# A change to a kernel

A Trainium2 kernel in raw Bass. Each change is traced through the code before it is run; then its result is given, and at the end why.

## The inputs

From the reference program:

~~~python
kernel_name = 'mk_gnn_preln_d2_gnn_r8_32d1f5'
~~~

The reference program's inputs, by name, type and shape:

~~~text
x: float32 [12500, 128]
src: int32 [200000]
dst: int32 [200000]
edge_type_4: int32 [200000]
edge_weight: float32 [200000]
L0_gnn_W1: float32 [4, 128, 128]
L0_gnn_root1: float32 [128, 128]
L0_gnn_b1: float32 [128]
L0_gnn_W2: float32 [4, 128, 128]
L0_gnn_root2: float32 [128, 128]
L0_gnn_b2: float32 [128]
L1_gnn_W: float32 [128, 128]
L1_gnn_b: float32 [128]
~~~

## The kernel

This version passes the check below. Parts that the changes do not touch are left out, as marked.

~~~python
import concourse.bass as bass
from concourse import mybir
from contextlib import ExitStack
P = 128
CG = 4
UG = 4
UC = CG * UG
RING = 4
# ... lines 9 to 14 stand in the diff
    fp32, bf16, i32 = mybir.dt.float32, mybir.dt.bfloat16, mybir.dt.int32
    ALU, ACT, AX = mybir.AluOpType, mybir.ActivationFunctionType, mybir.AxisListType.X
    REDUCE_MAX = bass.bass_isa.ReduceOp.max
    N, D = x.shape
    E = src.shape[0]
    R = W1.shape[0]
    RD = R * D
    NT = -(-N // P)
    last_rows = N - (NT - 1) * P
    ACC = max(NT * P, N + W)
    C = -(-E // P)
    tail_edges = E - (C - 1) * P
    NG = -(-C // CG)
    NU = -(-NG // UG)
    NI = -(-NU // RING)
    last_units = NU - (NI - 1) * RING
    last_chunks = C - (NU - 1) * UC
# ... lines 32 to 46 stand in the diff
        def sb(name, shape, dt=fp32):
            return ctx.enter_context(nc.sbuf_tensor(name, shape, dt))
        def sem(name):
            return ctx.enter_context(nc.semaphore(name))
        acc = sb("acc", [P, ACC])
        src_col, code_col = sb("src_col", [P, C], i32), sb("code_col", [P, C], i32)
        key_col, rel, key0 = sb("key_col", [P, C]), sb("rel", [P, C]), sb("key0", [P, C])
        type_col = sb("type_col", [P, C], bf16)
        w_col, sw_col = sb("w_col", [P, C]), sb("sw_col", [P, C])
        base_f = sb("base_f", [P, NG])
        base_i = sb("base_i", [1, NG], i32)
        first_node = sb("first_node", [P, NU * UG])
        idx = sb("idx", [P, NSLOT], i32)
        rows = sb("rows", [P, NSLOT, D])
        win = sb("win", [P, WIN])
        wide = win[:, 0:2 * UC * RW].rearrange("p (a c w) -> p a c w", a=2, w=RW)
        window = win[:, 0:NSLOT * W].rearrange("p (s w) -> p s w", w=W)
        gwindow = win[:, 0:RD]
# ... lines 65 to 71 stand in the diff
        gagg = st[:, 0, :]
        first_f = st[:, 1, 0:P]
        W1s, W2s = sb("W1s", [P, R, D]), sb("W2s", [P, R, D])
        W3s, W3T = sb("W3s", [P, D]), sb("W3T", [P, D])
        root1s, root2s = sb("root1s", [P, D]), sb("root2s", [P, D])
        b1s, b2s = sb("b1s", [P, 1]), sb("b2s", [P, 1])
        b3z, b3row = sb("b3z", [P, D]), sb("b3row", [P, D])
        ident = sb("ident", [P, P])
        zeros = sb("zeros", [P, P])
# ... lines 81 to 89 stand in the diff
        small = sb("small", [1, 4])
        flag = sb("flag", [1, 1], i32)
        gtmp = sb("gtmp", [P, 6])
        bank = [ctx.enter_context(nc.psum_tensor(f"bank{k}", [P, 512], fp32)) for k in range(8)]
        list_ps, first_ps, base_ps, w3_ps, ext_ps, extg_ps = bank[4:8], bank[3], bank[4], bank[5], bank[6], bank[7]
        half_ps, mix_ps, wide_ps, own0_ps, turn_ps = bank[0:4], bank[4], bank[5], bank[6], bank[7]
        own_ps = turn_ps[:, P:2 * P]
        agg_ps, fin_ps = bank[0:4], bank[4:6]
        s_first, s_first_f, s_first_t = sem("s_first"), sem("s_first_f"), sem("s_first_t")
        s_list = [sem(f"s_list{k}") for k in range(4)]
        s_weights = sem("s_weights")
        s_const, s_const_d = sem("s_const"), sem("s_const_d")
        s_cast_a, s_cast_d = sem("s_cast_a"), sem("s_cast_d")
        s_turned = sem("s_turned")
        s_copied_d, s_copied_a = sem("s_copied_d"), sem("s_copied_a")
        s_base, s_base_c = sem("s_base"), sem("s_base_c")
        s_ext, s_ext_t, s_ext_b, s_extg = sem("s_ext"), sem("s_ext_t"), sem("s_ext_b"), sem("s_extg")
        s_flag = sem("s_flag")
        s_w3, s_w3c = sem("s_w3"), sem("s_w3c")
        s_clear = sem("s_clear")
        s_step = sem("s_step")
        s_hold = sem("s_hold")
# ... lines 112 to 124 stand in the diff
            sem(n) for n in ("s_gs", "s_gwindow", "s_gagg", "s_gagg_sb", "s_gmix", "s_gacc"))
        def wait(eng, s, v):
            if isinstance(v, int) and v <= 0:
                return
            eng.wait_ge(s, v)
        def hold(eng):
            eng.sem_inc(s_hold)
        def first(b, n):
            return isinstance(b, int) and b < n
        def units(eng, unit, whole=True):
            def body(i, n):
                for v in range(n):
                    unit(i, v)
            if whole:
                body(0, RING)
            with eng.Fori(1, NI - 2) as i:
                body(i, RING)
            body(NI - 2, RING)
            body(NI - 1, last_units)
# ... lines 144 to 149 left out
        def fours(eng, tile):
            for v in range(XR):
                tile(v, v, 0)
            with eng.Fori(1, NT // XR) as i:
                for v in range(XR):
                    tile(i * XR + v, v, i)
            for v in range(NT % XR):
                tile(NT // XR * XR + v, v, NT // XR)
        def groups_of(u):
            return range(UG) if not isinstance(u, int) else range(min(UG, NG - u * UG))
        def chunks_of(u):
            return UC if not isinstance(u, int) else min(UC, C - u * UC)
        def group_chunks(u, q):
            return CG if not isinstance(u, int) else min(CG, C - (u * UG + q) * CG)
        def columns(t, n=1):
            return acc[:, bass.ds(t * P, n * P)]
        def row_base(r, slot):
            v, k = divmod(slot, UC)
            last = v < last_units - 1 or (v == last_units - 1 and k < last_chunks)
# ... lines 169 to 184 stand in the diff
            weights = ((W1s[:, :, :], W1.rearrange("r f o -> f r o")), (root1s[:, :], root1),
                       (b1s[:, :], b1.rearrange("(p a) -> p a", a=1)), (W3s[:, :], W3),
                       (b3z[0:1, :], b3.rearrange("(p a) -> p a", p=1)),
                       (W2s[:, :, :], W2.rearrange("r f o -> f r o")), (root2s[:, :], root2),
                       (b2s[:, :], b2.rearrange("(p a) -> p a", a=1)))
# ... lines 190 to 201 stand in the diff
                    tile1_out(i * XR + v, v, True)
            for t in range(whole * XR, NT):
                tile1_out(t, t % XR, t < NT - XR)
            def tile2_out(t, s, i):
                eng.wait_ge(s_fin_a, t + (NT + 1))
                eng.dma_start(table2[bass.ds(t * P, P), :], st[:, s, 0:D]).then_inc(s_stored[s], 16)
                eng.wait_ge(s_fin_d, t + 1)
                eng.dma_start(x2[bass.ds(t * P, P), :], st[:, s, D:2 * D]).then_inc(s_stored[s], 16)
            tiles(eng, tile2_out)
            def load_x2(t, s):
                eng.dma_start(x_rows[:, s, :], x2[bass.ds(t * P, P), :]).then_inc(s_load[s], 16)
# ... lines 213 to 216 left out
            def tile_out(t, s, more):
                eng.wait_ge(s_fin_d, t + (NT + 1))
                n = last_rows if isinstance(t, int) and t == NT - 1 else P
                eng.dma_start(out[bass.ds(t * P, n), :], st[0:n, s, 0:D]).then_inc(s_stored[s], 16)
# ... lines 221 to 225 left out
            for t in range(NT - 2, NT):
# ... lines 227 to 233 stand in the diff
            eng.affine_select(out=ident[:, :], in_=ident[:, :], compare_op=ALU.not_equal, fill=1.0,
                              base=0, pattern=[[-1, P]], channel_multiplier=1).then_inc(s_const, 1)
            eng.iota(iota[:, :], [[1, RD]], base=0, channel_multiplier=0,
# ... lines 237 to 269 stand in the diff
            with eng.Else():
                for k in range(NSLOT):
                    eng.wait_ge(s_row[k], 16)
# ... lines 273 to 279 stand in the diff
                eng.dma_start(to[:, 0:full].rearrange("p (t e) -> p t e", e=P),
# ... lines 281 to 285 left out
                              arr[(C - 1) * P:E].rearrange("(p e) -> p e", p=1)).then_inc(s_list[a], 16)
# ... lines 287 to 292 stand in the diff
                part = lists[a][0:C - full, full:full + P]
                eng.activation(part, part.bitcast(i32), ACT.Copy).then_inc(s_cast_a, 1)
            def copy_lists(a):
                for t in range(MB):
# ... lines 297 to 299 left out
                    eng.activation((type_col if a == 0 else w_col)[:, t * 512:t * 512 + w], list_ps[n % 4][:, 0:w],
# ... lines 301 to 316 stand in the diff
                eng.activation(hT[:, s, :], turn_ps[:, 0:P], ACT.Copy).then_inc(s_hT, 1)
            def prep(r, t, s):
                wait(eng, s_fin, t + (r * NT - 1))
                hold(eng)
                if r == 0:
                    eng.activation(tile_T[:, s, :], columns(t), ACT.Relu, bias=b1s[:, 0:1]).then_inc(s_prep, 1)
                else:
                    eng.activation(tile_T[:, s, :], columns(t), ACT.Copy).then_inc(s_prep, 1)
            def finish0(t, s, n):
# ... lines 326 to 329 left out
                hold(eng)
                eng.activation(columns(t), own_ps, ACT.Identity, bias=b2s[:, 0:1]).then_inc(s_own_sb, 1)
            def finish1(t, s, n, events):
                root_of_var(t + events, s, 1)
                eng.wait_ge(s_shift, t + (events + 1))
                eng.wait_ge(s_stored[s], n * 32 + stored_by(1, 0))
                normalise(st[:, s, 0:D], fin_ps[s][:, 0:D], s, 0).then_inc(s_fin_a, 1)
            def first_round():
# ... lines 338 to 341 left out
                                   half_ps[v % 2 * 2 + h][:, 0:w * RW], ACT.Copy).then_inc(s_sums, 1)
# ... lines 343 to 352 stand in the diff
                            sums_out(u - 1, v - 1, q, 2)
# ... lines 354 to 365 stand in the diff
                            eng.wait_ge(s_own0_add, u - 1)
                            prep(0, u - 2, v % 2)
                units(eng, unit)
                sums_out(NU - 1, NU - 1, 0, 2)
                sums_out(NU - 1, NU - 1, 1, NG - (NU - 1) * UG - 2)
                finish0(NT - 3, (NT - 3) % 2, (NT - 3) // 2)
                eng.wait_ge(s_acc, NG)
# ... lines 373 to 377 left out
            def fast(r):
# ... lines 379 to 385 stand in the diff
                units(eng, unit)
# ... lines 387 to 399 stand in the diff
                            eng.activation(gagg, agg_ps[0][:, :], ACT.Copy).then_inc(s_gagg_sb, 1)
                eng.wait_ge(s_gacc, (r + 1) * C * NT)
# ... lines 402 to 417 stand in the diff
                fast(1)
                fast(2)
# ... lines 420 to 426 stand in the diff
            eng.transpose(first_ps[:, 0:P], first_f, ident[:, :]).then_inc(s_first_t, 1)
# ... lines 428 to 431 left out
            for n in range(4 * MB):
# ... lines 433 to 437 left out
                for t in range(4 * t4, min(4 * t4 + 4, CT)):
                    k = min(P, C - t * P)
                    ins = eng.transpose(list_ps[n % 4][:, (t % 4) * P:(t % 4) * P + k], lists[a][0:k, t * P:(t + 1) * P],
                                        ident[0:k, 0:k])
                ins.then_inc(s_turned, 1)
            eng.wait_ge(s_const_d, N_CONST_D)
            eng.wait_ge(*copied(4 * MB - 4))
            eng.wait_ge(s_copied_d, 2 * MB)
            eng.matmul(base_ps[:, 0:NG], row0[:, :], key_col[:, 0:C:CG], start=True, stop=True).then_inc(s_base, 1)
            eng.wait_ge(*copied(4 * MB - 3))
            eng.wait_ge(s_weights, 16 * N_WEIGHTS)
            eng.transpose(w3_ps[:, 0:P], W3s[:, :], ident[:, :])
            eng.matmul(w3_ps[:, P:P + D], row0[:, :], b3z[:, :], start=True, stop=True).then_inc(s_w3, 1)
            eng.wait_ge(s_copied_a, 2 * MB)
            eng.wait_ge(s_ext, 1)
            eng.transpose(ext_ps[0:5, 0:P], ext[:, :], ident[:, :]).then_inc(s_ext_t, 1)
            eng.wait_ge(s_ext_b, 1)
            eng.matmul(extg_ps[:, 0:5], extb[:, :], ident[0:5, 0:5], start=True, stop=True).then_inc(s_ext_t, 1)
            eng.wait_ge(s_base_c, 1)
            eng.wait_ge(s_w3c, 1)
            eng.wait_ge(s_flag, 1)
            narrow = eng.value_load(flag[0:1, 0:1], min_val=0, max_val=1)
            def mix(rhs, w):
# ... lines 461 to 469 stand in the diff
                eng.matmul(own0_ps[:, 0:P], root1s[:, :], hT[:, s, :], start=True, stop=True).then_inc(s_own0, 1)
            def finish0(t, s, x_slot):
# ... lines 472 to 477 left out
                eng.matmul(own_ps, x_rows[:, x_slot, :], ident[:, :], start=False, stop=True).then_inc(s_own, 1)
            def finish(r, t, s):
                eng.wait_ge(s_prep, t + (r * NT + 1))
                if r == 1 and first(t, 2):
                    eng.wait_ge(s_fin_a, NT)
                    eng.wait_ge(s_acc, NG)
                elif r == 1:
                    eng.wait_ge(s_fin_a, t + (NT - 1))
                elif first(t, 2):
                    eng.wait_ge(s_fin_a, 2 * NT)
                wait(eng, s_fin_d, t + ((r - 1) * NT - 1))
                if r == 1:
                    eng.transpose(fin_ps[s][:, 0:D], tile_T[:, s, :], ident[:, :]).then_inc(s_fin, 1)
                else:
                    eng.matmul(fin_ps[s][:, 0:D], tile_T[:, s, :], W3T[:, :], start=True, stop=True).then_inc(s_fin, 1)
            def first_round():
                def mix_unit(u, v, w):
                    eng.wait_ge(s_sums, u * 2 + 2)
                    wait(eng, s_acc, u * UG)
                    mix(lambda k: sums[:, v % 2, 0:w, k * W:(k + 1) * W], w * W).then_inc(s_mix, 1)
                def unit(i, v):
                    u = i * RING + v
                    for q in range(UG):
                        h = q // 2
                        if q in groups_of(u):
                            n = group_chunks(u, q)
                            g = u * UG + q
# ... lines 505 to 518 stand in the diff
                    if not first(u, 2):
                        finish0(u - 2, v % 2, (v - 2) % XR)
                units(eng, unit)
                mix_unit(NU - 1, NU - 1, NG - (NU - 1) * UG)
                for t in range(NT - 2, NT):
                    finish0(t, t % 2, t % XR)
            def fast(r):
                def unit(i, v):
                    u = i * RING + v
                    eng.wait_ge(s_window, u + ((r - 1) * NU + 1))
                    if not first(u, RING) or r > 1:
                        eng.wait_ge(s_acc, u * UG + (r * NG - (RING - 1) * UG) if not first(u, RING) else r * NG)
                    for q in groups_of(u):
                        n = group_chunks(u, q)
                        for k in range(n):
                            slot = v * UC + q * CG + k
                            eng.wait_ge(s_row[slot], i * 16 + (row_base(r, slot) + 16))
                            ins = eng.matmul(agg_ps[v][:, q * W:(q + 1) * W], rows[:, slot, :], window[:, slot, :],
                                             start=(k == 0), stop=(k == n - 1))
                    ins.then_inc(s_agg, 1)
                    if not first(u, 2):
# ... lines 540 to 542 left out
                units(eng, unit)
                for t in range(NT - 2, NT):
# ... lines 545 to 554 stand in the diff
                        eng.wait_ge(s_gwindow, event)
                        if r == 0:
                            eng.matmul(agg_ps[0][:, :], rows[:, 0, :], gwindow, start=True, stop=True).then_inc(s_gagg, 1)
                            eng.wait_ge(s_gagg_sb, event)
                            mix(lambda k: gagg[:, k * P:(k + 1) * P], P).then_inc(s_gmix, 1)
                        else:
# ... lines 561 to 568 stand in the diff
                        finish(r, t, v)
                eng.wait_ge(s_gacc, (r + 1) * C * NT)
                (fours if r == 0 else tiles)(eng, tile)
            with eng.If(narrow == 1):
                first_round()
                fast(1)
                fast(2)
# ... lines 576 to 582 stand in the diff
                steps[0] += 1
                ins.then_inc(s_step, 1)
# ... lines 585 to 589 left out
            eng.memset(eps[:, :], LN_EPS).then_inc(s_const_d, 1)
            eng.memset(zeros[:, :], 0.0).then_inc(s_const_d, 1)
            eng.memset(row0[0:1, :], 1.0).then_inc(s_const_d, 1)
# ... lines 593 to 598 stand in the diff
            eng.tensor_copy(part, part.bitcast(i32)).then_inc(s_cast_d, 1)
            for t in range(MB):
                w = min(512, C - t * 512)
                lo = t * 512
                eng.wait_ge(s_turned, MB + t + 1)
                eng.wait_ge(s_copied_a, t + 1)
                eng.tensor_copy(src_col[:, lo:lo + w], list_ps[(MB + t) % 4][:, 0:w])
                eng.scalar_tensor_tensor(out=code_col[:, lo:lo + w], in0=list_ps[(MB + t) % 4][:, 0:w], scalar=float(R),
                                         in1=type_col[:, lo:lo + w], op0=ALU.mult, op1=ALU.add).then_inc(s_copied_d, 1)
# ... lines 608 to 616 left out
            eng.tensor_copy(base_i[0:1, :], base_ps[0:1, 0:NG])
            link(eng.tensor_copy(base_f[:, :], base_ps[:, 0:NG]))
            eng.sem_inc(s_base_c)
            eng.wait_ge(s_copied_d, 2 * MB)
            gf = C // CG
            cf = gf * CG
            eng.wait_ge(s_const, 4)
            link(eng.tensor_tensor(first_node[:, 0:NG], base_f[:, :], first_node[:, 0:NG], ALU.subtract))
            eng.tensor_reduce(ext[:, 4:5], first_node[:, 0:NG], axis=AX, op=ALU.min)
            link(eng.tensor_tensor(
                rel[:, 0:cf].rearrange("p (g j) -> p g j", j=CG), key_col[:, 0:cf].rearrange("p (g j) -> p g j", j=CG),
                base_f[:, 0:gf].unsqueeze(2).to_broadcast([P, gf, CG]), ALU.subtract))
# ... lines 629 to 632 left out
            eng.tensor_scalar(ext[:, 4:5], ext[:, 4:5], -1.0, None, ALU.mult)
            link(eng.tensor_scalar(ext[:, 1:4:2], ext[:, 1:4:2], -1.0, None, ALU.mult))
            eng.sem_inc(s_ext)
            link(eng.scalar_tensor_tensor(out=key0[:, :], in0=type_col[:, :], scalar=float(W), in1=rel[:, :],
                                          op0=ALU.mult, op1=ALU.add))
# ... lines 638 to 648 left out
            link(eng.reciprocal(wscale[:, :], wscale[:, :]))
            link(eng.tensor_scalar(sw_col[:, :], w_col[:, :], extg[:, 3:4], wscale[:, 0:1], ALU.add, ALU.mult))
            link(eng.tensor_scalar(small[:, 0:1], extg[0:1, 0:1], float(W), None, ALU.is_lt))
            link(eng.tensor_scalar(small[:, 1:2], extg[0:1, 1:2], 0.0, None, ALU.is_le))
            link(eng.tensor_scalar(small[:, 3:4], extg[0:1, 4:5], float(P), None, ALU.is_le))
# ... lines 654 to 680 stand in the diff
                wait(eng, s_acc, g + r * NG)
# ... lines 682 to 686 left out
            def finish1(t, s, n, events):
                eng.wait_ge(s_fin, t + (NT + 1))
                mean_and_var(t + events, s, [fin_ps[s][:, 0:D]])
                eng.wait_ge(s_stored[s], n * 32 + stored_by(1, 0))
                eng.tensor_tensor(st[:, s, D:2 * D], fin_ps[s][:, 0:D], b3row[:, :], ALU.add).then_inc(s_fin_d, 1)
                eng.tensor_copy(columns(t), zeros[:, :]).then_inc(s_zero, 1)
                scale_and_shift(t + events, s, 1)
            def finish2(t, s, n):
                eng.wait_ge(s_fin, t + (2 * NT + 1))
                eng.wait_ge(s_stored[s], n * 16 + stored_by(2, 0))
                eng.wait_ge(s_load[s], n * 16 + (x_loads(s) + 16))
                eng.tensor_tensor(st[:, s, 0:D], fin_ps[s][:, 0:D], x_rows[:, s, :], ALU.add).then_inc(s_fin_d, 1)
            def sums_ready(r):
# ... lines 700 to 710 stand in the diff
                    for q in range(w):
                        add(0, u * UG + q, mix_ps[:, q * W:(q + 1) * W])
                def unit(i, v):
                    u = i * RING + v
# ... lines 715 to 729 stand in the diff
                                c = u * UC + (q * CG + k)
# ... lines 731 to 737 stand in the diff
                        if q == 2 and not first(u, 1):
                            adds(u - 1, v - 1, UG)
                        if q == 3 and not first(u, 1):
                            eng.wait_ge(s_acc, u * UG)
                            add_own0(u - 1)
                units(eng, unit)
                adds(NU - 1, NU - 1, NG - (NU - 1) * UG)
                eng.wait_ge(s_acc, NG)
                add_own0(NT - 1)
            def fast(r):
                code, wt = (code_col, sw_col) if r < 2 else (src_col, w_col)
                def compare(c, v, n):
                    eng.tensor_tensor(window[:, v * UC:v * UC + n, :], iota[:, 0:W].unsqueeze(1).to_broadcast([P, n, W]),
                                      rel[:, bass.ds(c, n)].unsqueeze(2).to_broadcast([P, n, W]), ALU.is_equal).then_inc(s_eq, 1)
                def weigh(c, v, n, u):
                    eng.wait_ge(s_eq, u + ((r - 1) * NU + 1))
                    slots = window[:, v * UC:v * UC + n, :]
                    eng.tensor_tensor(slots, slots, wt[:, bass.ds(c, n)].unsqueeze(2).to_broadcast([P, n, W]),
                                      ALU.mult).then_inc(s_window, 1)
                if r == 1:
                    eng.wait_ge(s_half, 2 * NU)
                for u in range(RING):
                    take_idx(code, u * UC, u, UC)
                for u in range(RING):
                    compare(u * UC, u, UC)
                    weigh(u * UC, u, UC, u)
                sums_ready(r)
                def unit(i, v):
                    u = i * RING + v
                    eng.wait_ge(s_agg, u + ((r - 1) * NU + 1))
                    ahead = not isinstance(u, int) or u + RING < NU
                    n = chunks_of(u + RING) if ahead else 0
                    c = u * UC + RING * UC
                    for q in groups_of(u):
                        add(r, u * UG + q, agg_ps[v][:, q * W:(q + 1) * W])
# ... lines 773 to 776 left out
                        if ahead and q == 2:
                            weigh(c, v, n, u + RING)
                    if not first(u, 2):
# ... lines 780 to 786 stand in the diff
                for t in range(NT - 2, NT):
                    finish(t, t % 2, t // 2)
            def general(r):
# ... lines 790 to 806 stand in the diff
                    with eng.Fori(0, NT) as v:
# ... lines 808 to 810 left out
                        eng.tensor_tensor(at, key_col[:, bass.ds(c, 1)], start, ALU.subtract).then_inc(s_gs, 1)
                        if r == 0:
# ... lines 813 to 816 left out
                            eng.tensor_tensor(ok, ok, key, ALU.mult).then_inc(s_gs, 1)
                            eng.tensor_tensor(at, at, ty, ALU.add).then_inc(s_gs, 1)
                            eng.wait_ge(s_gs, so_far + 5)
                            eng.tensor_tensor(at, at, ok, ALU.mult).then_inc(s_gs, 1)
# ... lines 821 to 824 left out
                        eng.tensor_scalar(gwindow[:, 0:width], iota[:, 0:width], at, wt,
                                          ALU.is_equal, ALU.mult).then_inc(s_gwindow, 1)
# ... lines 827 to 829 left out
                        eng.tensor_tensor(a, a, mix_ps[:, 0:P], ALU.add).then_inc(s_gacc, 1)
# ... lines 831 to 842 stand in the diff
            with eng.If(narrow == 1):
# ... lines 844 to 849 left out
N_CONST_D = 3
N_WEIGHTS = 8
_INS = ['x', 'src', 'dst', 'edge_type_4', 'edge_weight', 'L0_gnn_W1', 'L0_gnn_root1', 'L0_gnn_b1', 'L0_gnn_W2',
        'L0_gnn_root2', 'L0_gnn_b2', 'L1_gnn_W', 'L1_gnn_b']
def kernel(**inputs):
# ... lines 855 to 860 left out
    for name in _INS:
        a = _np.ascontiguousarray(inputs[name])
        arrays[f"in_{name}_dram"] = a
        args.append(nc.dram_tensor(f"in_{name}_dram", a.shape, _mybir.dt.from_np(a.dtype), kind="ExternalInput").ap())
    x = inputs['x']
    args.append(nc.dram_tensor("out_0_dram", tuple(x.shape), _mybir.dt.float32, kind="ExternalOutput").ap())
# ... lines 867 to 869 left out
~~~

## The check

Each version is built for the chip and then run in the instruction-level simulator with its race detector on. The run must end, and the outputs must be finite and agree with the reference within bounds. A version can fail by a data race, a semaphore race, a deadlock, NaN or inf, wrong values, a read of memory that it has not written, or a refusal by the build. The simulator fills memory that was never written with NaN and refuses most reads of bytes that still belong to an earlier tile.

## Change 1, to the kernel above

~~~diff
--- before.py
+++ after.py
@@ -9,6 +9,8 @@
 NSLOT = RING * UC
 W = 48
 XR = 4
+BT = 7
+EARLY = 2
 LN_EPS = 1e-5
 RANGE_EPS = 1e-8
 def build(nc, x, src, dst, etype, weight, W1, root1, b1, W2, root2, b2, W3, b3, out):
@@ -32,15 +34,19 @@
     CT = -(-C // P)
     MB = -(-CT // 4)
     RW = R * W
+    NB = NT // BT
+    RAW = RING * UG
     WIN = max(2 * UC * RW, 4 * CT * P)
     full = (CT - 1) * P
     rest = C - full - 1
     LIST_LOADS = (CT > 1) + (rest > 0) + 1 + (tail_edges < P)
+    assert NT % BT == 0 and RING == XR
     assert D == P and RD == 512 and NU == NT and NT % 2 == 0 and last_units == 2 and NI > 4
     assert NG <= 512 and MB >= 4 and CT > 1 and NSLOT <= P and NG > (NU - 1) * UG + 2
+    table0 = nc.dram_tensor("table0", (N, D), fp32, kind="Internal").ap()
     table1 = nc.dram_tensor("table1", (NT * P, RD), fp32, kind="Internal").ap()
     table2 = nc.dram_tensor("table2", (NT * P, D), fp32, kind="Internal").ap()
-    gathered = (x, table1.rearrange("n (r d) -> (n r) d", d=D), table2)
+    gathered = (table0, table1.rearrange("n (r d) -> (n r) d", d=D), table2)
     x2 = nc.dram_tensor("x2", (NT * P, D), fp32, kind="Internal").ap()
     ctx = ExitStack()
     with ctx:
@@ -65,7 +71,7 @@
         lists = [win[:, a * CT * P:(a + 1) * CT * P] for a in range(4)]
         sums = sb("sums", [P, 2, UG, RW])
         x_rows = sb("x_rows", [P, XR, D])
-        h_rows = sb("h_rows", [P, 2, D])
+        h_rows = sb("h_rows", [P, XR, D])
         hT = sb("hT", [P, 2, P])
         tile_T = sb("tile_T", [P, 2, P])
         st = sb("st", [P, 2, RD])
@@ -81,9 +87,9 @@
         row0 = sb("row0", [P, P])
         iota = sb("iota", [P, RD])
         eps = sb("eps", [P, 1])
-        stats = sb("stats", [P, 2, CG + 1, 6])
-        mv = sb("mv", [P, 2, CG + 1, 2])
-        std, rstd, shift = (sb(n, [P, 2, CG + 1]) for n in ("std", "rstd", "shift"))
+        stats = sb("stats", [P, 2, BT, 6])
+        mv = sb("mv", [P, 2, BT, 2])
+        std, rstd, shift = (sb(n, [P, 2, BT]) for n in ("std", "rstd", "shift"))
         ext, extg = sb("ext", [P, 5]), sb("extg", [P, 5])
         extm, extb = sb("extm", [5, 1]), sb("extb", [5, P])
         wscale = sb("wscale", [P, 1])
@@ -112,13 +118,15 @@
         s_idx, s_eq, s_window = sem("s_idx"), sem("s_eq"), sem("s_window")
         s_row = [sem(f"s_row{k}") for k in range(NSLOT)]
         s_agg, s_acc = sem("s_agg"), sem("s_acc")
-        s_stats, s_mv, s_std, s_rstd, s_shift, s_norm = (
-            sem(n) for n in ("s_stats", "s_mv", "s_std", "s_rstd", "s_shift", "s_norm"))
+        s_stats, s_mv, s_std, s_rstd, s_shift, s_norm, s_tab = (
+            sem(n) for n in ("s_stats", "s_mv", "s_std", "s_rstd", "s_shift", "s_norm", "s_tab"))
         s_wide, s_half, s_sums, s_mix = (sem(n) for n in ("s_wide", "s_half", "s_sums", "s_mix"))
         s_hturn, s_hT, s_own0, s_own0_add = (sem(n) for n in ("s_hturn", "s_hT", "s_own0", "s_own0_add"))
         s_prep, s_fin, s_fin_a, s_fin_d = (sem(n) for n in ("s_prep", "s_fin", "s_fin_a", "s_fin_d"))
         s_own, s_own_sb, s_zero = sem("s_own"), sem("s_own_sb"), sem("s_zero")
         s_load = [sem(f"s_load{k}") for k in range(XR)]
+        s_hload = [sem(f"s_hload{k}") for k in range(XR)]
+        s_x, s_tabled = [sem(f"s_x{b}") for b in range(NB)], sem("s_tabled")
         s_stored = [sem("s_stored0"), sem("s_stored1")]
         s_gidx, s_grow = sem("s_gidx"), sem("s_grow")
         s_gs, s_gwindow, s_gagg, s_gagg_sb, s_gmix, s_gacc = (
@@ -169,16 +177,33 @@
             return 16 * r * (NI - 1 + last)
         def stored_by(r, n):
             return 16 * ((0, 0, 3 * NT // 2)[r] if r != 1 else NT // 2) + 16 * n * (1, 2, 1)[r]
+        def block(b):
+            return acc[:, b * BT * P:(b + 1) * BT * P].rearrange("p (t d) -> p t d", d=D)
+        def block_parts(b):
+            if b < NB - 1:
+                return [(0, BT, P)]
+            return [(0, BT - 1, P), (BT - 1, BT, last_rows)]
+        TABLED = 16 * sum(len(block_parts(b)) for b in range(NB))
+        def x_blocks(b):
+            return 16 * len(block_parts(b))
         def x_loads(s):
             return 16 * len(range(s, NT, XR))
-        block = ctx.enter_context(nc.Block())
-        @block.sync
+        program = ctx.enter_context(nc.Block())
+        @program.sync
         def _(eng):
             first_edges = src[0:P * P].rearrange("(p e) -> p e", e=P)
             eng.dma_start(first_f.bitcast(i32), first_edges).then_inc(s_first, 16)
+            for b in range(NB):
+                for lo, hi, n in block_parts(b):
+                    eng.dma_start(block(b)[0:n, lo:hi, :],
+                                  x[(b * BT + lo) * P:(b * BT + hi - 1) * P + n, :].rearrange("(t p) d -> p t d", p=n)
+                                  ).then_inc(s_x[b], 16)
             def load_x(t, s):
                 n = last_rows if isinstance(t, int) and t == NT - 1 else P
                 eng.dma_start(x_rows[0:n, s, :], x[bass.ds(t * P, n), :]).then_inc(s_load[s], 16)
+            def load_h(t, s):
+                n = last_rows if isinstance(t, int) and t == NT - 1 else P
+                eng.dma_start(h_rows[0:n, s, :], table0[bass.ds(t * P, n), :]).then_inc(s_hload[s], 16)
             for t in range(XR):
                 load_x(t, t)
             eng.wait_ge(s_const_d, N_CONST_D)
@@ -190,12 +215,21 @@
             assert len(weights) == N_WEIGHTS
             for to, fr in weights:
                 eng.dma_start(to, fr).then_inc(s_weights, 16)
+            for b in range(NB):
+                eng.wait_ge(s_tab, b + 1)
+                for lo, hi, n in block_parts(b):
+                    eng.dma_start(table0[(b * BT + lo) * P:(b * BT + hi - 1) * P + n, :].rearrange("(t p) d -> p t d", p=n),
+                                  block(b)[0:n, lo:hi, :]).then_inc(s_tabled, 16)
+            eng.wait_ge(s_tabled, TABLED)
+            for t in range(XR):
+                load_h(t, t)
             def tile1_out(t, v, more):
                 eng.wait_ge(s_fin_a, t + 1)
                 eng.dma_start(table1[bass.ds(t * P, P), :], st[:, v % 2, :]).then_inc(s_stored[v % 2], 16)
                 if more:
                     eng.wait_ge(s_own, t + 1)
                     load_x(t + XR, v)
+                    load_h(t + XR, v)
             whole = (NT - XR) // XR
             with eng.Fori(0, whole) as i:
                 for v in range(XR):
@@ -227,7 +261,7 @@
                 tile_out(t, t % 2, False)
             for s in range(2):
                 eng.wait_ge(s_stored[s], stored_by(2, NT // 2))
-        @block.gpsimd
+        @program.gpsimd
         def _(eng):
             eng.memset(ident[:, :], 0.0).then_inc(s_const, 1)
             eng.wait_ge(s_const, 1)
@@ -237,33 +271,35 @@
                      allow_small_or_imprecise_dtypes=True).then_inc(s_const, 1)
             eng.iota(first_node[:, :], [[P, NU], [0, UG]], base=0, channel_multiplier=0,
                      allow_small_or_imprecise_dtypes=True).then_inc(s_const, 1)
-            def gather(r, slot, signal):
+            def gather(table, slot, signal):
                 eng.indirect_dma_start(
-                    out=rows[:, slot, :], out_offset=None, in_=gathered[r][:, :],
+                    out=rows[:, slot, :], out_offset=None, in_=table[:, :],
                     in_offset=bass.IndirectOffsetOnAxis(ap=idx[:, slot:slot + 1], axis=0)).then_inc(signal, 16)
-            def gather_unit(r, i, v):
+            def gather_unit(table, r, i, v):
                 u = i * RING + v
                 eng.wait_ge(s_idx, u + (r * NU + 1))
                 hold(eng)
                 for k in range(chunks_of(u)):
-                    gather(r, v * UC + k, s_row[v * UC + k])
+                    gather(table, v * UC + k, s_row[v * UC + k])
             for v in range(RING):
-                gather_unit(0, 0, v)
+                gather_unit(x, 0, 0, v)
             eng.wait_ge(s_flag, 1)
             narrow = eng.value_load(flag[0:1, 0:1], min_val=0, max_val=1)
             def table_ready(r):
-                if r > 0:
+                if r == 0:
+                    eng.wait_ge(s_tabled, TABLED)
+                else:
                     for s in range(2):
                         eng.wait_ge(s_stored[s], stored_by(r, 0))
             def fast(r):
                 table_ready(r)
-                units(eng, lambda i, v: gather_unit(r, i, v), whole=r > 0)
+                units(eng, lambda i, v: gather_unit(gathered[r], r, i, v), whole=r > 0)
             def general(r):
                 table_ready(r)
                 with eng.Fori(0, C) as c:
                     eng.wait_ge(s_gidx, c + (r * C + 1))
                     hold(eng)
-                    gather(r, 0, s_grow)
+                    gather(gathered[r], 0, s_grow)
             with eng.If(narrow == 1):
                 for r in range(3):
                     fast(r)
@@ -273,7 +309,7 @@
                 eng.sem_inc(s_clear)
                 for r in range(3):
                     general(r)
-        @block.scalar
+        @program.scalar
         def _(eng):
             for a, arr in ((0, etype), (1, src), (2, dst), (3, weight)):
                 to = lists[a] if arr is weight else lists[a].bitcast(i32)
@@ -287,6 +323,25 @@
                 if tail_edges < P:
                     eng.dma_start(to[rest:rest + 1, full + tail_edges:full + P],
                                   arr[E - (P - tail_edges):E].rearrange("(p e) -> p e", p=1)).then_inc(s_list[a], 16)
+            def root_of_var(e, p, n):
+                eng.wait_ge(s_mv, e + 1)
+                eng.activation(std[:, p, 0:n], mv[:, p, 0:n, 1], ACT.Sqrt, bias=eps[:, 0:1]).then_inc(s_std, 1)
+            def normalise(out_rows, in_rows, p, k):
+                n = out_rows.shape[0]
+                return eng.activation(out_rows, in_rows, ACT.Relu, bias=shift[0:n, p, k:k + 1], scale=rstd[0:n, p, k:k + 1])
+            def table_rows(b):
+                if b + 1 < NB:
+                    root_of_var(b + 1, (b + 1) % 2, BT)
+                eng.wait_ge(s_shift, b + 1)
+                for lo, hi, n in block_parts(b):
+                    for t in range(lo, hi):
+                        a = block(b)[0:n, t, :]
+                        ins = normalise(a, a, b % 2, t)
+                ins.then_inc(s_tab, 1)
+            eng.wait_ge(s_const_d, N_CONST_D)
+            root_of_var(0, 0, BT)
+            for b in range(EARLY - 1):
+                table_rows(b)
             for a in (0, 2):
                 eng.wait_ge(s_list[a], 16 * LIST_LOADS)
                 eng.activation(lists[a][:, 0:full], lists[a][:, 0:full].bitcast(i32), ACT.Copy)
@@ -301,16 +356,13 @@
                                    ACT.Copy).then_inc(s_copied_a, 1)
             copy_lists(0)
             copy_lists(3)
-            eng.memzero(acc[:, :]).then_inc(s_zero, 1)
-            eng.wait_ge(s_const_d, N_CONST_D)
+            for b in range(EARLY - 1, NB):
+                table_rows(b)
+            eng.wait_ge(s_tabled, TABLED)
+            eng.memzero(acc[:, 0:ACC // 2]).then_inc(s_zero, 1)
             eng.wait_ge(s_weights, 16 * N_WEIGHTS)
             eng.wait_ge(s_flag, 1)
             narrow = eng.value_load(flag[0:1, 0:1], min_val=0, max_val=1)
-            def root_of_var(e, p, n):
-                eng.wait_ge(s_mv, e + 1)
-                eng.activation(std[:, p, 0:n], mv[:, p, 0:n, 1], ACT.Sqrt, bias=eps[:, 0:1]).then_inc(s_std, 1)
-            def normalise(out_rows, in_rows, p, k):
-                return eng.activation(out_rows, in_rows, ACT.Relu, bias=shift[:, p, k:k + 1], scale=rstd[:, p, k:k + 1])
             def own_turned(t, s):
                 eng.wait_ge(s_hturn, t + 1)
                 wait(eng, s_own0, t - 1)
@@ -343,10 +395,10 @@
                 def unit(i, v):
                     u = i * RING + v
                     for q in range(UG):
-                        n = group_chunks(u, q) if q in groups_of(u) else 0
+                        n = group_chunks(u, q) if first(u, RING) else 0
                         g, p = u * UG + q, q % 2
                         if n:
-                            root_of_var(g, p, n + (q == 0))
+                            root_of_var(NB + g, p, n)
                         if q == 0 and not first(u, 3):
                             finish0(u - 3, (v - 3) % 2, i * 2 + (v - 3) // 2)
                         if q < 2 and not first(u, 1):
@@ -354,12 +406,10 @@
                         if q == 2:
                             own_turned(u, v % 2)
                         if n:
-                            eng.wait_ge(s_shift, g + 1)
+                            eng.wait_ge(s_shift, NB + g + 1)
                             for k in range(n):
                                 slot = rows[:, v * UC + q * CG + k, :]
                                 ins = normalise(slot, slot, p, k)
-                            if q == 0:
-                                ins = normalise(h_rows[:, v % 2, :], x_rows[:, v, :], p, n)
                             ins.then_inc(s_norm, 1)
                         if q == UG - 1 and not first(u, 2):
                             eng.wait_ge(s_acc, u * UG)
@@ -379,7 +429,7 @@
                 def unit(i, v):
                     u = i * RING + v
                     if r == 1 and not first(u, 2):
-                        finish1(u - 2, v % 2, i * 2 + (v - 2) // 2, NG)
+                        finish1(u - 2, v % 2, i * 2 + (v - 2) // 2, NB + RAW)
                     if not first(u, 1):
                         eng.wait_ge(s_acc, u * UG + (r * NG + UG) if not isinstance(u, int) else r * NG + min(u * UG + UG, NG))
                         prep(r, u - 1, (v - 1) % 2)
@@ -387,13 +437,10 @@
                 prep(r, NT - 1, (NT - 1) % 2)
                 if r == 1:
                     for t in range(NT - 2, NT):
-                        finish1(t, t % 2, t // 2, NG)
+                        finish1(t, t % 2, t // 2, NB + RAW)
             def general(r):
                 if r == 0:
                     with eng.Fori(0, C) as c:
-                        root_of_var(c, 0, 1)
-                        eng.wait_ge(s_shift, c + 1)
-                        normalise(rows[:, 0, :], rows[:, 0, :], 0, 0).then_inc(s_norm, 1)
                         with eng.Fori(0, NT) as v:
                             event = c * NT + v + 1
                             eng.wait_ge(s_gagg, event)
@@ -402,16 +449,13 @@
                 def tile(t, v, i):
                     s = v % 2
                     if r == 0:
-                        root_of_var(t + C, 0, 1)
-                        eng.wait_ge(s_shift, t + (C + 1))
-                        normalise(h_rows[:, s, :], x_rows[:, v, :], 0, 0).then_inc(s_norm, 1)
                         own_turned(t, s)
                         eng.wait_ge(s_own0_add, t + 1)
                     prep(r, t, s)
                     if r == 0:
                         finish0(t, s, i * 2 + v // 2)
                     elif r == 1:
-                        finish1(t, s, i, C + NT)
+                        finish1(t, s, i, NB)
                 (fours if r == 0 else tiles)(eng, tile)
             with eng.If(narrow == 1):
                 first_round()
@@ -420,7 +464,7 @@
             with eng.Else():
                 for r in range(3):
                     general(r)
-        @block.tensor
+        @program.tensor
         def _(eng):
             eng.wait_ge(s_const, 2)
             eng.wait_ge(s_first_f, 1)
@@ -461,9 +505,10 @@
                 for k in range(R):
                     ins = eng.matmul(mix_ps[:, 0:w], W1s[:, k, :], rhs(k), start=(k == 0), stop=(k == R - 1))
                 return ins
-            def own_turn(t, s):
+            def own_turn(i, t, slot):
+                eng.wait_ge(s_hload[slot], i * 16 + 16)
                 wait(eng, s_own_sb, t - 2)
-                eng.transpose(turn_ps[:, 0:P], h_rows[:, s, :], ident[:, :]).then_inc(s_hturn, 1)
+                eng.transpose(turn_ps[:, 0:P], h_rows[:, slot, :], ident[:, :]).then_inc(s_hturn, 1)
             def own0(t, s):
                 eng.wait_ge(s_hT, t + 1)
                 wait(eng, s_own0_add, t)
@@ -505,14 +550,18 @@
                             eng.wait_ge(s_wide, g + 1)
                             if q % 2 == 0:
                                 wait(eng, s_sums, u * 2 + (h - 3))
-                            eng.wait_ge(s_norm, g + 1)
+                            if first(u, RING):
+                                eng.wait_ge(s_norm, g + 1)
                             for k in range(n):
+                                if not first(u, RING):
+                                    slot = v * UC + q * CG + k
+                                    eng.wait_ge(s_row[slot], i * 16 + (row_base(0, slot) + 16))
                                 ins = eng.matmul(half_ps[v % 2 * 2 + h][:, q % 2 * RW:(q % 2 + 1) * RW], rows[:, v * UC + q * CG + k, :],
                                                  wide[:, v % 2, q * CG + k, :], start=(k == 0), stop=(k == n - 1))
                             if q % 2 == 1 or q == groups_of(u)[-1]:
                                 ins.then_inc(s_half, 1)
                         if q == 1:
-                            own_turn(u, v % 2)
+                            own_turn(i, u, v)
                             if not first(u, 1):
                                 mix_unit(u - 1, v - 1, UG)
                     own0(u, v % 2)
@@ -545,10 +594,7 @@
                     finish(r, t, t % 2)
             def general(r):
                 with eng.Fori(0, C) as c:
-                    if r == 0:
-                        eng.wait_ge(s_norm, c + 1)
-                    else:
-                        eng.wait_ge(s_grow, c * 16 + (r * C * 16 + 16))
+                    eng.wait_ge(s_grow, c * 16 + (r * C * 16 + 16))
                     hold(eng)
                     with eng.Fori(0, NT) as v:
                         event = c * NT + v + (r * C * NT + 1)
@@ -561,8 +607,7 @@
                             eng.matmul(mix_ps[:, 0:P], rows[:, 0, :], gwindow[:, 0:P], start=True, stop=True).then_inc(s_gmix, 1)
                 def tile(t, v, i):
                     if r == 0:
-                        eng.wait_ge(s_norm, t + (C + 1))
-                        own_turn(t, v % 2)
+                        own_turn(i, t, v)
                         own0(t, v % 2)
                         finish0(t, v % 2, v)
                     else:
@@ -576,7 +621,7 @@
             with eng.Else():
                 for r in range(3):
                     general(r)
-        @block.vector
+        @program.vector
         def _(eng):
             steps = [0]
             def link(ins):
@@ -593,6 +638,30 @@
             eng.wait_ge(s_first_t, 1)
             for u in range(RING):
                 eng.tensor_copy(idx[:, u * UC:(u + 1) * UC], first_ps[:, u * UC:(u + 1) * UC]).then_inc(s_idx, 1)
+            def mean_and_var(e, p, sources):
+                hold(eng)
+                for k, rows_k in enumerate(sources):
+                    ins = eng.bn_stats(stats[0:rows_k.shape[0], p, k, :], rows_k)
+                ins.then_inc(s_stats, 1)
+                eng.wait_ge(s_stats, e + 1)
+                hold(eng)
+                for k, rows_k in enumerate(sources):
+                    n = rows_k.shape[0]
+                    ins = eng.bn_aggr(mv[0:n, p, k, :], stats[0:n, p, k, :])
+                ins.then_inc(s_mv, 1)
+            def scale_and_shift(e, p, n):
+                eng.wait_ge(s_std, e + 1)
+                eng.reciprocal(rstd[:, p, 0:n], std[:, p, 0:n]).then_inc(s_rstd, 1)
+                eng.wait_ge(s_rstd, e + 1)
+                eng.scalar_tensor_tensor(out=shift[:, p, 0:n], in0=mv[:, p, 0:n, 0], scalar=-1.0, in1=rstd[:, p, 0:n],
+                                         op0=ALU.mult, op1=ALU.mult).then_inc(s_shift, 1)
+            def table_stats(b):
+                eng.wait_ge(s_x[b], x_blocks(b))
+                mean_and_var(b, b % 2, [block(b)[0:n, t, :] for lo, hi, n in block_parts(b) for t in range(lo, hi)])
+            table_stats(0)
+            for b in range(1, EARLY):
+                table_stats(b)
+                scale_and_shift(b - 1, (b - 1) % 2, BT)
             eng.wait_ge(s_list[1], 16 * LIST_LOADS)
             eng.tensor_copy(lists[1][:, 0:full], lists[1][:, 0:full].bitcast(i32))
             part = lists[1][0:C - full, full:full + P]
@@ -654,27 +723,17 @@
             link(eng.tensor_tensor(small[:, 2:3], small[:, 0:1], small[:, 1:2], ALU.mult))
             link(eng.tensor_tensor(small[:, 2:3], small[:, 2:3], small[:, 3:4], ALU.mult))
             eng.tensor_copy(flag[:, :], small[:, 2:3]).then_inc(s_flag, 1)
+            for b in range(EARLY, NB):
+                table_stats(b)
+                scale_and_shift(b - 1, (b - 1) % 2, BT)
+            scale_and_shift(NB - 1, (NB - 1) % 2, BT)
             eng.wait_ge(s_w3, 1)
             eng.tensor_copy(W3T[:, :], w3_ps[:, 0:P])
             eng.tensor_copy(b3row[:, :], w3_ps[:, P:P + D]).then_inc(s_w3c, 1)
+            eng.wait_ge(s_tabled, TABLED)
+            eng.memset(acc[:, ACC // 2:ACC], 0.0).then_inc(s_zero, 1)
             eng.wait_ge(s_flag, 1)
             narrow = eng.value_load(flag[0:1, 0:1], min_val=0, max_val=1)
-            def mean_and_var(e, p, sources):
-                hold(eng)
-                for k, rows_k in enumerate(sources):
-                    ins = eng.bn_stats(stats[:, p, k, :], rows_k)
-                ins.then_inc(s_stats, 1)
-                eng.wait_ge(s_stats, e + 1)
-                hold(eng)
-                for k in range(len(sources)):
-                    ins = eng.bn_aggr(mv[:, p, k, :], stats[:, p, k, :])
-                ins.then_inc(s_mv, 1)
-            def scale_and_shift(e, p, n):
-                eng.wait_ge(s_std, e + 1)
-                eng.reciprocal(rstd[:, p, 0:n], std[:, p, 0:n]).then_inc(s_rstd, 1)
-                eng.wait_ge(s_rstd, e + 1)
-                eng.scalar_tensor_tensor(out=shift[:, p, 0:n], in0=mv[:, p, 0:n, 0], scalar=-1.0, in1=rstd[:, p, 0:n],
-                                         op0=ALU.mult, op1=ALU.mult).then_inc(s_shift, 1)
             def add(r, g, sums_ps):
                 base = eng.value_load(base_i[0:1, bass.ds(g, 1)], min_val=0, max_val=N - 1)
                 a = acc[:, bass.ds(base, W)]
@@ -700,11 +759,11 @@
                 if r == 1:
                     eng.wait_ge(s_own_sb, NT)
                 elif r == 2:
-                    eng.wait_ge(s_zero, NT + 1)
+                    eng.wait_ge(s_zero, NT + 2)
             def take_idx(code, c, v, n):
                 eng.tensor_copy(idx[:, v * UC:v * UC + n], code[:, bass.ds(c, n)]).then_inc(s_idx, 1)
             def first_round():
-                eng.wait_ge(s_zero, 1)
+                eng.wait_ge(s_zero, 2)
                 def adds(u, v, w):
                     eng.wait_ge(s_mix, u + 1)
                     wait(eng, s_own0_add, u)
@@ -715,15 +774,12 @@
                     for q in range(UG):
                         n = group_chunks(u, q) if q in groups_of(u) else 0
                         g, p = u * UG + q, q % 2
+                        raw = n if first(u, RING) else 0
+                        if raw:
+                            for k in range(n):
+                                eng.wait_ge(s_row[v * UC + q * CG + k], 16)
+                            mean_and_var(NB + g, p, [rows[:, v * UC + q * CG + k, :] for k in range(n)])
                         if n:
-                            for k in range(n):
-                                slot = v * UC + q * CG + k
-                                eng.wait_ge(s_row[slot], i * 16 + (row_base(0, slot) + 16))
-                            sources = [rows[:, v * UC + q * CG + k, :] for k in range(n)]
-                            if q == 0:
-                                eng.wait_ge(s_load[v], i * 16 + 16)
-                                sources.append(x_rows[:, v, :])
-                            mean_and_var(g, p, sources)
                             if q == 0 and not first(u, 2):
                                 eng.wait_ge(s_half, u * 2 - 2)
                             for k in range(n):
@@ -731,7 +787,8 @@
                                 ins = eng.tensor_scalar(wide[:, v % 2, q * CG + k, :], iota[:, 0:RW], key0[:, bass.ds(c, 1)],
                                                         sw_col[:, bass.ds(c, 1)], ALU.is_equal, ALU.mult)
                             ins.then_inc(s_wide, 1)
-                            scale_and_shift(g, p, n + (q == 0))
+                            if raw:
+                                scale_and_shift(NB + g, p, n)
                         if q == 1 and not first(u, 1) and (not isinstance(u, int) or u + RING - 1 < NU):
                             eng.wait_ge(s_half, u * 2)
                             take_idx(src_col, u * UC + (RING - 1) * UC, (v - 1) % RING, chunks_of(u + RING - 1))
@@ -780,7 +837,7 @@
                         finish(u - 2, v % 2, i * 2 + (v - 2) // 2)
                 def finish(t, s, n):
                     if r == 1:
-                        finish1(t, s, n, NG)
+                        finish1(t, s, n, NB + RAW)
                     else:
                         finish2(t, s, n)
                 units(eng, unit)
@@ -790,17 +847,13 @@
                 code, weights = ((src_col, sw_col), (code_col, sw_col), (src_col, w_col))[r]
                 if r == 0:
                     eng.wait_ge(s_clear, 1)
-                    eng.wait_ge(s_zero, 1)
+                    eng.wait_ge(s_zero, 2)
                 sums_ready(r)
                 pre, per = 3, 8 if r == 0 else 2
                 with eng.Fori(0, C) as c:
                     start, at, wt, ty, ok, key = (gtmp[:, k:k + 1] for k in range(6))
                     done = c * (NT * per + pre) + (0, C * (NT * 8 + 3), C * (NT * 10 + 6))[r]
                     eng.tensor_copy(idx[:, 0:1], code[:, bass.ds(c, 1)]).then_inc(s_gidx, 1)
-                    if r == 0:
-                        eng.wait_ge(s_grow, c * 16 + 16)
-                        mean_and_var(c, 0, [rows[:, 0, :]])
-                        scale_and_shift(c, 0, 1)
                     eng.memset(start, 0.0).then_inc(s_gs, 1)
                     eng.tensor_copy(wt, weights[:, bass.ds(c, 1)]).then_inc(s_gs, 1)
                     eng.tensor_scalar(ty, type_col[:, bass.ds(c, 1)], float(P), 1.0, ALU.mult, ALU.add).then_inc(s_gs, 1)
@@ -831,12 +884,9 @@
                         eng.wait_ge(s_gacc, event)
                 def tile(t, v, i):
                     if r == 0:
-                        eng.wait_ge(s_load[v], i * 16 + 16)
-                        mean_and_var(t + C, 0, [x_rows[:, v, :]])
-                        scale_and_shift(t + C, 0, 1)
                         add_own0(t)
                     elif r == 1:
-                        finish1(t, v, i, C + NT)
+                        finish1(t, v, i, NB)
                     else:
                         finish2(t, v, i)
                 (fours if r == 0 else tiles)(eng, tile)
~~~

### Trace

1. Inventory, in diff order.
- Constants BT and EARLY; NB, RAW, asserts, the DRAM `table0`, and `gathered[0]`.
- `h_rows` goes from 2 to XR slots; `stats`, `mv`, `std`, `rstd`, `shift` become BT wide.
- New semaphores `s_tab`, `s_hload`, `s_x`, `s_tabled`; helpers `block` and `block_parts`; `program` replaces the old block name.
- Sync: x blocks into `acc`, stores to `table0`, `load_h`.
- GpSimd: first four units gather from x, later ones from `table0`.
- Scalar: `table_rows`, half of the clear, normalising only for the first RING units.
- Tensor: `own_turn` waits on `s_hload`; later units wait on `s_row`.
- Vector: table statistics, other half of the clear, event offsets NB and NB+RAW, and removed `s_load` and `s_row` waits.

2. Sizes. NT is a multiple of 14 with NT % 4 == 2; MB >= 4 and NG <= 512 leave 98 or 126. With NT = 98, NB is 14, and `acc` of 98 tiles takes about 49 KiB. `h_rows` grows by 1024 bytes and the statistics by 176. Rows (32 KiB), win (26 KiB), about 46 KiB of per-chunk columns and the rest come to roughly 190 KB, over 20 KB under the usable size. Twenty added semaphores (14+4+2) bring the total near 150 of the 256 on the core, of which some are reserved.

3. Are the x blocks read before they land? Sync increments `s_x[b]` 16 per part. The last block has two parts, and `x_blocks(b)` asks for 32. Each wait is for a full total on a semaphore of its own. The last part covers tile 97 with `last_rows` rows, and bn_stats, bn_aggr and normalise all use `0:n`. `root_of_var` reads all partitions of `mv[:, 1, 0:7, 1]`; block 11 filled those earlier, so nothing is unwritten.

4. Do the table events cycle? Vector: stats 0, stats 1, shift 0 (needs `s_std` 1). Scalar: root 0 (needs `s_mv` 1), root 1 (needs `s_mv` 2), wait `s_shift` 1, normalise 0, `s_tab` 1. After the list work: stats 2, shift 1; scalar root 2, then block 1. Last: scalar root 13 runs inside `table_rows(12)`, Vector shift 13, then `table_rows(13)` sees `s_shift` 14. Meanwhile the tensor list transposes do not depend on table blocks. No cycle.

5. Are the two-slot statistics overwritten early? Shift b waits `s_std` b+1, produced by root b, which Scalar issues after normalising block b-2; ScalarE is strict FIFO. Root b+1 waits `s_mv` b+2, after Vector issued shift b-1, so `std` is free. Entry to `first_round` uses event 14 on slot 0 after block 13 on slot 1. Events 14..29 are the 16 raw groups, and finish1 starts at 30 = NB+RAW. In general mode round 0 has no events, so NB is right.

6. `acc` reuse. Stores wait `s_tab`; both clears wait `s_tabled` at TABLED = 16*15 = 240, the total of all stores. `ACC // 2` splits the clear without overlap. `s_zero` reaches 2 from the clears, then NT more from finish1; the waits 2 and NT+2 agree.

7. Gathers in `first_round`. Unit 4 (i=1) waits `s_row` for 1*16+0+16 = 32: one x gather plus one table gather. Index refill for u+3 waits `s_half` at u*2. That now implies the row landing through the tensor wait, so both `idx` and `rows` are free. `row_base(0, slot)` is 0 up to the last trip. `wide` refill waits `s_half` u*2-2, covering unit u-2; in the last unit groups 0..2 give increments at q=1 and q=2, still two.

8. General mode. Tensor now waits `s_grow` c*16+16, and gathers wait for `table0`. Vector writes the next index only after `s_gacc` for the previous chunk. These orders hold.

9. `h_rows`. `own_turn(i, u, v)` waits `s_hload[v]` for i*16+16. The refill `load_h(t + XR, v)` follows `eng.wait_ge(s_own, t + 1)`, later than the transpose of tile t. Unit u needs tile u-4 to have `s_own` and `s_fin_a`; tensor `finish0(u-4)` ends unit u-2 and Scalar's runs in unit u-1. This is live and ordered.

10. `x_rows`, whose waits were removed. Writer: `eng.dma_start(x_rows[0:n, s, :], x[...]).then_inc(s_load[s], 16)`. Reader still present: tensor `finish0`, `eng.matmul(own_ps, x_rows[:, x_slot, :], ident[:, :], start=False, stop=True)`. The old chain was Vector `eng.wait_ge(s_load[v], i * 16 + 16)`, statistics, `s_shift`, Scalar normalise, `s_norm`, tensor. Both first-round `s_load` waits, fast and general, are gone, and `s_norm` now stops at 16.

11. Does anything else order that read? Take tile 4, slot 0. After `s_own` 1, Sync issues `load_x(4, 0)` then `load_h(4, 0)`. Tensor waits `s_hload[0]` 32, transposes, and in unit 6 `finish0(4, 0, 0)` reads `x_rows[:, 0, :]`. One tie is that the h load was issued later on the same queue. The Trainium skill's DMA page says completion is not FIFO per issuing engine and that only the full semaphore count shows that the data landed. Tile 0 is similar: its x load was issued long before on the same queue. The remaining printed `s_load` wait is in Vector finish2, in round 2.

12. Could the left-out lines of tensor `finish0` hold a wait? They are six lines and not shown. Its arguments `(t, s, x_slot)` carry no trip count, though a value could be formed from t. The change leaves them alone, and the earlier chain made such a wait needless. This stays an uncertainty.

13. Weighing. Table construction, event counts, clears and gathers close. The possible fault left is the tensor read of `x_rows` with no wait on `s_load` ahead of it on the printed lines; if nothing else orders it, the data would usually arrive in time, so an ordering report is likelier than bad numbers. The forecast is a data race on `x_rows`, subject to the hidden lines of `finish0`.

Verdict before the run: it fails with a data race (chance of passing: 36 in 100).

### Result

The version passed the check.

## Why change 1 passed

A near version deadlocked:

~~~text
DeadlockException: Deadlock detected!
simulate(): machine quiescent with 11 timeline(s) still parked — deadlock:
  Core 0: DVE waits for ACT, ACT waits for PE, PE waits for DVE.
  The program has branches, so an instruction said to be still to come may never run.
  Core 0: DVE is stuck at I-6302 (Reciprocal, kernel.py:649): s_std (Sem198) is 0 and must be >= 1. ACT I-2618 (Activation, kernel.py:341) would add 1, but comes 6 instructions after I-2609, where ACT is stuck; 47 more instructions would add to it.
[cut]
~~~

From that version to this one (the hunks that bear on the fault; one other is left out):

~~~diff
--- before.py
+++ after.py
@@ -11,4 +11,5 @@
 XR = 4
 BT = 7
+EARLY = 2
 LN_EPS = 1e-5
 RANGE_EPS = 1e-8
@@ -323,4 +324,23 @@
                     eng.dma_start(to[rest:rest + 1, full + tail_edges:full + P],
                                   arr[E - (P - tail_edges):E].rearrange("(p e) -> p e", p=1)).then_inc(s_list[a], 16)
+            def root_of_var(e, p, n):
+                eng.wait_ge(s_mv, e + 1)
+                eng.activation(std[:, p, 0:n], mv[:, p, 0:n, 1], ACT.Sqrt, bias=eps[:, 0:1]).then_inc(s_std, 1)
+            def normalise(out_rows, in_rows, p, k):
+                n = out_rows.shape[0]
+                return eng.activation(out_rows, in_rows, ACT.Relu, bias=shift[0:n, p, k:k + 1], scale=rstd[0:n, p, k:k + 1])
+            def table_rows(b):
+                if b + 1 < NB:
+                    root_of_var(b + 1, (b + 1) % 2, BT)
+                eng.wait_ge(s_shift, b + 1)
+                for lo, hi, n in block_parts(b):
+                    for t in range(lo, hi):
+                        a = block(b)[0:n, t, :]
+                        ins = normalise(a, a, b % 2, t)
+                ins.then_inc(s_tab, 1)
+            eng.wait_ge(s_const_d, N_CONST_D)
+            root_of_var(0, 0, BT)
+            for b in range(EARLY - 1):
+                table_rows(b)
             for a in (0, 2):
                 eng.wait_ge(s_list[a], 16 * LIST_LOADS)
@@ -337,21 +357,6 @@
             copy_lists(0)
             copy_lists(3)
-            def root_of_var(e, p, n):
-                eng.wait_ge(s_mv, e + 1)
-                eng.activation(std[:, p, 0:n], mv[:, p, 0:n, 1], ACT.Sqrt, bias=eps[:, 0:1]).then_inc(s_std, 1)
-            def normalise(out_rows, in_rows, p, k):
-                n = out_rows.shape[0]
-                return eng.activation(out_rows, in_rows, ACT.Relu, bias=shift[0:n, p, k:k + 1], scale=rstd[0:n, p, k:k + 1])
-            eng.wait_ge(s_const_d, N_CONST_D)
-            root_of_var(0, 0, BT)
-            for b in range(NB):
-                if b + 1 < NB:
-                    root_of_var(b + 1, (b + 1) % 2, BT)
-                eng.wait_ge(s_shift, b + 1)
-                for lo, hi, n in block_parts(b):
-                    for t in range(lo, hi):
-                        a = block(b)[0:n, t, :]
-                        ins = normalise(a, a, b % 2, t)
-                ins.then_inc(s_tab, 1)
+            for b in range(EARLY - 1, NB):
+                table_rows(b)
             eng.wait_ge(s_tabled, TABLED)
             eng.memzero(acc[:, 0:ACC // 2]).then_inc(s_zero, 1)
@@ -654,5 +659,4 @@
                 eng.wait_ge(s_x[b], x_blocks(b))
                 mean_and_var(b, b % 2, [block(b)[0:n, t, :] for lo, hi, n in block_parts(b) for t in range(lo, hi)])
-            EARLY = 3
             table_stats(0)
             for b in range(1, EARLY):
~~~

The riskiest place is the start of the table work. Vector runs `scale_and_shift(b - 1, (b - 1) % 2, BT)` before it casts `lists[1]`, and that call opens with `eng.wait_ge(s_std, e + 1)`. Scalar must therefore raise `s_std` before it waits on anything that needs the cast.

In the near version Vector had `EARLY = 3`, while Scalar issued `root_of_var(0, 0, BT)` only after `copy_lists(3)`. The message shows the cycle. DVE is stuck at I-6302 with `s_std` 0. ACT I-2618 would add 1, but stands 6 instructions behind I-2609, where ACT waits for PE, and PE waits for DVE. ACT is likely stuck in `copy_lists` and PE likely on the list cast; the message names neither wait.

This version puts `root_of_var(0, 0, BT)` and `for b in range(EARLY - 1):` with `table_rows(b)` before Scalar's casts. With `EARLY = 2`, Vector does statistics 0 and 1, then shift 0. Scalar does root 0, root 1 (`s_mv` 2, already reachable), then waits `s_shift` 1. Neither needs PE's list work. Later blocks follow the list copies on both engines. The rule, from code and message: an in-order stream cannot reach the increment it owes while parked at an earlier wait.

The trace in hindsight. The forecast was wrong. Steps 10 to 12 found no printed `s_load` wait ahead of the tensor read of `x_rows`, and step 13 made that gap the verdict. The run reported no race.

Step 4 reached "No cycle" correctly, but its reason is false: "the tensor list transposes do not depend on table blocks". Vector's `then_inc(s_cast_d, 1)` stands behind `scale_and_shift(0, ...)`, so work that needs that cast waits for Scalar's root 0. What keeps this safe is that Scalar's `root_of_var(0, 0, BT)` precedes its list work. The step listed that order without naming it as the protection.

Step 2 derives 98 or 126 for NT, then sums space only for 98. The printed shape of x and `NT = -(-N // P)` choose 98, so NB = 14 and TABLED = 240 in steps 4 to 6 are this kernel's values.

To carry over. When work shared by two in-order engines moves ahead of another handshake, check that both engines move the same blocks, and walk each wait through the third engine that links the two handshakes.
